# A change to a kernel

A Trainium2 kernel in Tile. Each change is traced through the code before it is run; then its result is given, and at the end why.

## The inputs

From the reference program:

~~~python
kernel_name = 'mk_conv_seq_d2_conv_nchw128_84f03d'
~~~

The reference program's inputs, by name, type and shape:

~~~text
x: float32 [4, 128, 64, 64]
L0_conv_norm_w: float32 [128]
L0_conv_norm_b: float32 [128]
L0_conv_qkv_w: float32 [384, 128]
L0_conv_qkv_b: float32 [384]
L0_conv_proj_w: float32 [128, 128]
L0_conv_proj_b: float32 [128]
L1_conv_w1: float32 [128, 128, 3, 3]
L1_conv_alpha1: float32 [1]
L1_conv_gamma1: float32 [128]
L1_conv_beta1: float32 [128]
L1_conv_w2: float32 [128, 128, 3, 3]
L1_conv_alpha2: float32 [1]
L1_conv_gamma2: float32 [128]
L1_conv_beta2: float32 [128]
~~~

## The kernel

This version passes the check below. Parts that the changes do not touch are left out, as marked.

~~~python
import math
from contextlib import ExitStack
import concourse.bass as bass
import concourse.tile as tile
from concourse import mybir
from concourse.masks import make_identity
from concourse._compat import with_exitstack
F32 = mybir.dt.float32
AF = mybir.ActivationFunctionType
ALU = mybir.AluOpType
AX = mybir.AxisListType
PSUM = bass.MemoryType.PSUM
P = 128
GROUP = 16
HEADS = 4
D = 32
TAPS = 9
FB = 512
EPS = 1e-5
QN, QP = -4.0, 3.0
SPLIT = 1.5 * 2.0**15
ROUND = 1.5 * 2.0**23
F32R = mybir.dt.float32r
I32 = mybir.dt.int32
LIMIT = 1e12
# ... lines 26 to 51 left out
def _fast(tc, x, norm_w, norm_b, qkv_wt, qkv_b, proj_wt, proj_b,
          w1, alpha1, gamma1, beta1, w2, alpha2, gamma2, beta2, out, outer):
    flag = outer.enter_context(tc.tile_pool(name="flag", bufs=1))
    cnt = flag.tile([1, 1], I32, name="cnt")
    with ExitStack() as ctx:
        ctx.enter_context(tc.manual_schedule())
        _fast_body(ctx, tc, x, norm_w, norm_b, qkv_wt, qkv_b, proj_wt, proj_b,
                   w1, alpha1, gamma1, beta1, w2, alpha2, gamma2, beta2, out, cnt)
    return tc.nc.values_load(cnt[0:1, 0:1], min_val=0, max_val=P)
def _fast_body(ctx, tc, x, norm_w, norm_b, qkv_wt, qkv_b, proj_wt, proj_b,
               w1, alpha1, gamma1, beta1, w2, alpha2, gamma2, beta2, out, cnt):
    nc = tc.nc
    B, C, H, W = x.shape
    assert C == P and W == 64
    N = H * W
    RB = FB // W
    NB = N // FB
    NK = N // P
    KB = FB // P
    SCALE = D ** -0.5
    PW = W + 2
    const = ctx.enter_context(tc.tile_pool(name="const", bufs=1))
    small = ctx.enter_context(tc.tile_pool(name="small", bufs=2))
    def column(v, name):
        t = const.tile([P, 1], F32, name=name)
        nc.gpsimd.dma_start(out=t, in_=v.rearrange("(c o) -> c o", o=1))
        return t
    gavg = const.tile([P, P], F32, name="gavg")
# ... lines 80 to 85 left out
    mhalf = const.tile([P, 1], F32, name="mhalf")
    nc.gpsimd.memset(mhalf, -0.5)
    ones = const.tile([P, D], F32, name="ones")
    nc.gpsimd.memset(ones, 1.0)
    worst = const.tile([P, FB // D], F32, name="worst")
    nc.gpsimd.memset(worst, 0.0)
    nw, nb = column(norm_w, "nw"), column(norm_b, "nb")
    wqkv = const.tile([P, 3 * P], F32, name="wqkv")
    nc.gpsimd.dma_start(out=wqkv, in_=qkv_wt)
    bkq = const.tile([P, 2], F32, name="bkq")
    nc.gpsimd.dma_start(out=bkq[:, 0:1], in_=qkv_b[P : 2 * P].rearrange("(c o) -> c o", o=1))
    nc.gpsimd.dma_start(out=bkq[:, 1:2], in_=qkv_b[0:P].rearrange("(c o) -> c o", o=1))
    bv = const.tile([P, P], F32, name="bv")
    nc.gpsimd.dma_start(out=bv, in_=qkv_b[2 * P : 3 * P].partition_broadcast(P))
    wp = const.tile([P, P], F32, name="wp")
# ... lines 101 to 104 left out
    def rsqrt_eps(var, name):
        r = small.tile([P, 1], F32, name=name, tag="rs")
        nc.vector.tensor_scalar(r, var, EPS, None, ALU.add)
        nc.gpsimd.tensor_tensor(r, r, mhalf, ALU.pow)
        return r
    dram = ctx.enter_context(tc.tile_pool(name="dram", bufs=1, space=bass.MemoryType.DRAM))
    wq = [const.tile([P, TAPS, P], F32R, name="wq0")]
    wqd = dram.tile([P, TAPS, P], F32, name="wqd")
    alpha_s = []
    gfac = 1.0 / math.sqrt(float(P * P * TAPS) * QP)
    def quant_tasks(pool):
        tasks = []
        for i, (w, alpha) in enumerate(((w1, alpha1), (w2, alpha2))):
            al = const.tile([P, 1], F32, name=f"al{i}")
            nc.gpsimd.dma_start(out=al, in_=alpha.partition_broadcast(P))
            t = {n: const.tile([P, 1], F32, name=f"{n}{i}")
                 for n in ("ag", "a_s", "a_c", "a_h", "a_l", "inv", "ninv")}
            alpha_s.append(t["a_s"])
            def scalars(al=al, t=t):
                nc.vector.tensor_scalar(t["ag"], al, gfac, None, ALU.mult)
                nc.vector.tensor_tensor(t["a_s"], al, t["ag"], ALU.subtract)
                nc.vector.tensor_tensor(t["a_s"], t["ag"], t["a_s"], ALU.add)
                nc.vector.tensor_scalar(t["a_c"], t["a_s"], 4097.0, None, ALU.mult)
                nc.vector.tensor_tensor(t["a_h"], t["a_c"], t["a_s"], ALU.subtract)
                nc.vector.tensor_tensor(t["a_h"], t["a_c"], t["a_h"], ALU.subtract)
                nc.vector.tensor_tensor(t["a_l"], t["a_s"], t["a_h"], ALU.subtract)
                nc.vector.reciprocal(t["inv"], t["a_s"])
                nc.vector.tensor_scalar(t["ninv"], t["inv"], -1.0, None, ALU.mult)
                yield
            tasks.append(scalars)
            for c in range(3):
                def taps(i=i, c=c, w=w, t=t):
                    tk, tq = (pool.tile([P, 2, FB], F32, name=f"t{n}{i}{c}", tag=n) for n in "kq")
# ... lines 138 to 165 left out
    kpool = ctx.enter_context(tc.tile_pool(name="kpool", bufs=NB + 1))
    pss = ctx.enter_context(tc.tile_pool(name="pss", bufs=3, space=PSUM))
    psa = ctx.enter_context(tc.tile_pool(name="psa", bufs=2, space=PSUM))
    y0 = [dram.tile([P, N], F32, name=f"y0_{b}") for b in range(B)]
    BR = 2 * RB
    KW = (BR + 2) * PW
    att = ExitStack()
    vpool = att.enter_context(tc.tile_pool(name="vpool", bufs=NB + 1))
    qpool = att.enter_context(tc.tile_pool(name="qpool", bufs=2))
    stage = att.enter_context(tc.tile_pool(name="stage", bufs=1))
    xpool = att.enter_context(tc.tile_pool(name="xpool", bufs=3))
    ppool = att.enter_context(tc.tile_pool(name="ppool", bufs=9))
    rpool = att.enter_context(tc.tile_pool(name="rpool", bufs=1))
    sums = att.enter_context(tc.tile_pool(name="sums", bufs=2))
    wpool = att.enter_context(tc.tile_pool(name="wpool", bufs=1))
    def stack_tile(name):
        return kpool.tile([P, KW], F32R, name=name, tag="k")
    def f32(t):
        return t.bitcast(F32)
    def x_chunk(b, j):
        return x[b].rearrange("c h w -> c (h w)")[:, j * FB : (j + 1) * FB]
    def load_x(b, j):
        t = xpool.tile([P, FB], F32, name=f"x{b}_{j}", tag="x")
        nc.sync.dma_start(out=t, in_=x_chunk(b, j))
        return t
    norm = {}
    def norm_parts(b, st):
        mv = small.tile([P, 2], F32, name=f"mv{b}", tag="mv")
        mean = small.tile([P, 1], F32, name=f"mean{b}", tag="mean")
        dv = small.tile([P, 1], F32, name=f"dv{b}", tag="dv")
        gm = {}
        def zero():
            nc.vector.bn_aggr(mv, st.rearrange("p j s -> p (j s)"))
        def one():
            gm[0] = psa.tile([P, FB], F32, name=f"gm{b}", tag="a")
            nc.tensor.matmul(gm[0][:, 0:1], gavg, mv[:, 0:1], start=True, stop=True)
        def two():
            nc.vector.tensor_tensor(dv, mv[:, 0:1], gm[0][:, 0:1], ALU.subtract)
            nc.vector.scalar_tensor_tensor(dv, dv, dv, mv[:, 1:2], ALU.mult, ALU.add)
            nc.vector.tensor_copy(mean, gm[0][:, 0:1])
        def three():
            gm[1] = psa.tile([P, FB], F32, name=f"gv{b}", tag="a")
            nc.tensor.matmul(gm[1][:, 0:1], gavg, dv, start=True, stop=True)
        def four():
            r = rsqrt_eps(gm[1][:, 0:1], f"gr{b}")
            a = small.tile([P, 1], F32, name=f"ga{b}", tag="ga")
            nc.vector.tensor_tensor(a, r, nw, ALU.mult)
            c = small.tile([P, 1], F32, name=f"gc{b}", tag="gc")
            nc.vector.scalar_tensor_tensor(c, mean, a, nb, ALU.mult, ALU.subtract)
            wn = wpool.tile([P, 3 * P], F32, name=f"wn{b}", tag="wn")
            nc.vector.tensor_scalar(wn, wqkv, a, None, ALU.mult)
            cb = wpool.tile([P, P], F32, name=f"cb{b}", tag="cb")
            nc.vector.tensor_copy(cb, c.to_broadcast([P, P]))
            norm[b] = [wn, c, cb]
        def five():
            wn, c, cb = norm[b]
            gm[2] = psa.tile([P, FB], F32, name=f"gb{b}", tag="a")
            nc.tensor.matmul(gm[2][:, 0:1], wqkv[:, P : 2 * P], c, start=True, stop=True)
            nc.tensor.matmul(gm[2][:, 1:2], wqkv[:, 0:P], c, start=True, stop=True)
        def six():
            b2 = wpool.tile([P, 2], F32, name=f"b2_{b}", tag="b2")
            nc.vector.tensor_tensor(b2, bkq, gm[2][:, 0:2], ALU.subtract)
            norm[b][1] = b2
        def five_v():
            gm[3] = psa.tile([P, FB], F32, name=f"gw{b}", tag="a")
            nc.tensor.matmul(gm[3][:, 0:P], norm[b][2], wqkv[:, 2 * P : 3 * P],
                             start=True, stop=True)
        def six_v():
            bvn = wpool.tile([P, P], F32, name=f"bvn{b}", tag="bvn")
            nc.vector.tensor_tensor(bvn, bv, gm[3][:, 0:P], ALU.subtract)
            norm[b][2] = bvn
# ... lines 237 to 239 left out
    def keep_warm(count):
        t = psa.tile([P, FB], F32, name=f"idle{count}", tag="a")
        for _ in range(count):
            nc.tensor.matmul(t[:, 0:P], gavg, gavg, start=True, stop=True)
    def banded(out, w, x):
        for c in range(HEADS):
            cs = slice(c * D, (c + 1) * D)
            nc.tensor.matmul(out[cs, :], w[:, cs], x, start=True, stop=True)
    def project_parts(b, j, xin, start=False):
        for u, n, shape in ((kd, "kd", [2, P, FB]), (qd, "qd", [2, P, FB]), (vd, "vd", [P, FB])):
            if (b, j) not in u:
                u[b, j] = dram.tile(shape, F32, name=f"{n}{b}_{j}")
        ps = {}
        def bank(what):
            if start and what != "v":
                t = pss.tile([P, 2, FB], F32, name=f"p{what}{b}_{j}", tag="s")
                return t[:, 0, :]
            return psa.tile([P, FB], F32, name=f"p{what}{b}_{j}", tag="a")
        def staged(n, what):
            if start:
                t = ppool.tile([P, HEADS, FB], F32, name=f"{what}st{b}_{j}", tag="p")[:, :n, :]
            else:
                tag = "kq"[j % 2] if what == "q" and b == 0 else what
                t = stage.tile([P, n, FB], F32, name=f"{what}st{b}_{j}", tag=tag)
            return t
        halves = [slice(i * FB // 2, (i + 1) * FB // 2) for i in range(2)]
        def mm(what, o, i):
            if i == 0:
                ps[what] = bank(what)
            cs = halves[i]
            banded(ps[what][:, cs], norm[b][0][:, o : o + P], xin()[:, cs])
        def parts(what, o, dst):
            t = staged(2, what)
            bias = norm[b][1][:, o : o + 1]
            hi, lo = (t[:, i, :].bitcast(F32R) for i in range(2))
            nc.scalar.activation(hi, ps[what], AF.Identity, bias=bias)
            nc.vector.scalar_tensor_tensor(lo, ps[what], bias, t[:, 0, :], ALU.add, ALU.subtract)
            if start and j == 0:
                direct(what, t)
            else:
                (nc.sync if start else nc.gpsimd).dma_start(out=dst[b, j].rearrange("s p n -> p s n"), in_=t)
        def mmv(i):
            if i == 0:
                ps["v"] = bank("v")
            for i in range(i * KB // 2, (i + 1) * KB // 2):
                banded(ps["v"][:, i * P : (i + 1) * P], xin()[:, i * P : (i + 1) * P],
                       norm[b][0][:, 2 * P : 3 * P])
        def evac_v():
            if b == 0:
                v = vs[b, j] = vpool.tile([P, KB, P], F32, name=f"v{b}_{j}", tag="v")
                v = v.rearrange("p i f -> p (i f)")
            else:
                v = staged(1, "v")[:, 0, :]
            nc.vector.tensor_tensor(v.rearrange("p (i f) -> p i f", f=P),
                                    ps["v"].rearrange("p (i f) -> p i f", f=P),
                                    norm[b][2].unsqueeze(1).to_broadcast([P, KB, P]), ALU.add)
            if b > 0:
                nc.gpsimd.dma_start(out=vd[b, j], in_=v)
        return dict(k=(lambda: mm("k", P, 0), lambda: mm("k", P, 1), lambda: parts("k", 0, kd)),
                    q=(lambda: mm("q", 0, 0), lambda: mm("q", 0, 1), lambda: parts("q", 1, qd)),
                    v=(lambda: mmv(0), lambda: mmv(1), evac_v))
    def k_tile(b, j):
        ks[b, j] = stack_tile(f"k{b}_{j}")[:, : 2 * FB].rearrange("p (g n) -> p g n", n=FB)
        return ks[b, j]
    def q_tile(b, j):
        qs[b, j] = qpool.tile([P, 2, 2, FB], F32R, name=f"q{b}_{j}", tag="q")
        return qs[b, j]
    def direct(what, t):
        u = k_tile(0, 0) if what == "k" else q_tile(0, 0)
        engines = (nc.sync, nc.gpsimd) if what == "k" else (nc.scalar, nc.sync, nc.gpsimd)
        for g in range(2):
            for c, s in enumerate((0, 2, 1, 3)):
                i, part = divmod(s, 2)
                h = 2 * g + i
                src = t[h * D : (h + 1) * D, :, :]
                eng = engines[(4 * g + c) % len(engines)]
                if what == "k":
                    eng.dma_start(out=f32(u)[s * D : (s + 1) * D, g, :], in_=src[:, part, :])
                else:
                    eng.dma_start(out=f32(u)[s * D : (s + 1) * D, g, :, :], in_=src)
    def load_k(b, j):
        k = k_tile(b, j)
        for s in range(4):
            i, part = divmod(s, 2)
            src = kd[b, j][part].rearrange("(g i d) n -> i d g n", i=2, d=D)
            nc.sync.dma_start(out=f32(k)[s * D : (s + 1) * D, :, :], in_=src[i])
    def load_v(b, j):
        v = vs[b, j] = vpool.tile([P, KB, P], F32, name=f"v{b}_{j}", tag="v")
        nc.sync.dma_start(out=v.rearrange("p i f -> p (i f)"), in_=vd[b, j])
    def load_q(b, j):
        q = q_tile(b, j)
        src = qd[b, j].rearrange("s (g i d) n -> i g d s n", i=2, d=D)
        for s in range(4):
            for g in range(2):
                nc.sync.dma_start(out=f32(q)[s * D : (s + 1) * D, g, :, :], in_=src[s // 2, g])
    blocks = [(b, qb) for b in range(B) for qb in range(NB)]
    pts, acc, rsum, msum = {}, {}, {}, {}
    MOVED = (4, 9, 14, 19, 24, 28)
    def scores(pair):
# ... lines 339 to 341 left out
        q, k = qs[b, qb], ks[b, kt // KB]
        c0 = (kt % KB) * P
        if half == 0:
            pts[step] = ppool.tile([P, HEADS, FB], F32, name=f"p{n}_{kt}", tag="p")
        s = pss.tile([P, 2, FB], F32, name=f"s{n}_{kt}_{half}", tag="s")
        for part in range(2):
            for i in range(2):
                r = slice(64 * i, 64 * (i + 1))
                nc.tensor.matmul(s[:, i, :], k[r, half, c0 : c0 + P], q[r, half, part, :],
                                 start=(part == 0), stop=(part == 1))
        nc.scalar.activation(pts[step][:, 2 * half : 2 * half + 2, :], s, AF.Exp, scale=SCALE)
    def weights(step, half):
        n, kt = divmod(step, NK)
        v = vs[blocks[n][0], kt // KB]
        pt = pts[step]
        if kt == 0 and half == 0:
            acc[n] = psa.tile([P, FB], F32, name=f"acc{n}", tag="a")
        cs = slice(half * FB // 2, (half + 1) * FB // 2)
        for h in range(HEADS):
            nc.tensor.matmul(acc[n][h * D : (h + 1) * D, cs], v[:, kt % KB, h * D : (h + 1) * D],
                             pt[:, h, cs], start=(kt == 0 and half == 0),
                             stop=(kt == NK - 1 and half == 1))
        if half == 0:
            return
        if kt in MOVED:
            if kt == MOVED[0]:
                msum[n] = rpool.tile([P, HEADS, FB], F32, name=f"rm{n}", tag="rm")
                nc.gpsimd.dma_start(out=msum[n], in_=pt)
            else:
                nc.gpsimd.dma_start(out=msum[n], in_=pt, accum_op=ALU.add)
        elif kt == 1:
            rsum[n] = sums.tile([P, HEADS, FB], F32, name=f"r{n}", tag="r")
# ... lines 374 to 376 left out
    def finish_parts(n):
        b, qb = blocks[n]
        av = rpool.tile([P, FB], F32, name=f"av{n}", tag="av")
        rc = rpool.tile([P, FB], F32, name=f"rc{n}", tag="rc")
        t = {}
        def copy():
            nc.scalar.copy(av, acc[n])
        def total(r, first, end, cs=slice(0, FB)):
            if "l" not in t:
                t["l"] = psa.tile([P, FB], F32, name=f"l{n}", tag="a")
            for h in range(HEADS):
                nc.tensor.matmul(t["l"][h * D : (h + 1) * D, cs], ones, r[:, h, cs],
                                 start=first, stop=end)
        def merge():
            nc.gpsimd.dma_start(out=rsum[n], in_=msum[n], accum_op=ALU.add)
        def evacuate():
            t["ls"] = stage.tile([P, FB], F32, name=f"ls{n}", tag="ls")
            nc.scalar.copy(t["ls"], t["l"])
        def sums(i):
            total(rsum[n], True, True, slice(i * FB // 2, (i + 1) * FB // 2))
            if i == 1:
                evacuate()
        def sums_at_once():
            total(msum[n], True, False)
            total(rsum[n], False, True)
            evacuate()
            for j in range(4):
                cs = slice(j * P, (j + 1) * P)
                nc.vector.reciprocal(rc[:, cs], t["ls"][:, cs])
            weigh()
        def bounds():
            most = [small.tile([P, 1], F32, name=f"most{i}") for i in range(2)]
            for u, m in zip((t["ls"], rc), most):
                nc.vector.tensor_reduce(m, u, AX.X, ALU.max)
                nc.vector.tensor_tensor(worst[:, 0:1], worst[:, 0:1], m, ALU.add)
        def spread():
            t["lq"] = rpool.tile([P, FB // D], F32, name=f"lq{n}", tag="lq")
            nc.sync.dma_start(out=t["lq"], in_=t["ls"][0:P:D, :])
        def invert():
            t["rq"] = rpool.tile([P, FB // D], F32, name=f"rq{n}", tag="rq")
            nc.vector.reciprocal(t["rq"], t["lq"])
            t["rd"] = dram.tile([HEADS, FB], F32, name=f"rd{n}")
            nc.sync.dma_start(out=t["rd"].rearrange("h (j c) -> (h j) c", c=FB // D), in_=t["rq"])
            nc.vector.tensor_tensor(worst, worst, t["lq"], ALU.add)
            nc.vector.tensor_tensor(worst, worst, t["rq"], ALU.add)
        def gather():
            nc.sync.dma_start(out=rc, in_=t["rd"].unsqueeze(1).to_broadcast([HEADS, D, FB]))
        def weigh():
            nc.vector.tensor_tensor(av, av, rc, ALU.mult)
        def residual():
            t["x"] = load_x(b, qb)
        def project():
            t["o"] = psa.tile([P, FB], F32, name=f"po{n}", tag="a")
            banded(t["o"], wp, av)
        def store():
            nc.vector.scalar_tensor_tensor(t["x"], t["o"], bp, t["x"], ALU.add, ALU.add)
            nc.gpsimd.dma_start(out=y0[b][:, qb * FB : (qb + 1) * FB], in_=t["x"])
        return dict(copy=copy, merge=merge, sums=sums, sums_at_once=sums_at_once, bounds=bounds,
                    spread=spread, invert=invert, gather=gather,
                    weigh=weigh, residual=residual, project=project, store=store)
    def band_tile(name):
        return stack_tile(name).rearrange("p (r w) -> p r w", w=PW)
    def border(t, g):
        nc.gpsimd.memset(f32(t)[:, :, 0:1], 0.0)
        nc.gpsimd.memset(f32(t)[:, :, W + 1 : W + 2], 0.0)
        r0, r1 = g * BR - 1, g * BR + BR + 1
        if r0 < 0:
            nc.gpsimd.memset(f32(t)[:, 0, 1 : 1 + W], 0.0)
        if r1 > H:
            nc.gpsimd.memset(f32(t)[:, BR + 1, 1 : 1 + W], 0.0)
        lo, hi = max(r0, 0), min(r1, H)
        return f32(t)[:, lo - r0 : hi - r0, 1 : 1 + W], lo, hi
    def split(t, name):
        hi, lo = band_tile(f"hi{name}"), band_tile(f"lo{name}")
        nc.vector.tensor_copy(hi, f32(t))
        nc.vector.tensor_tensor(lo, f32(t), f32(hi), ALU.subtract)
        return hi, lo
    raw, ready = {}, {}
    def load_band(b, g):
        raw[b, g] = t = band_tile(f"t0_{b}_{g}")
        inner, lo, hi = border(t, g)
        nc.sync.dma_start(out=inner, in_=y0[b].rearrange("p (h w) -> p h w", w=W)[:, lo:hi, :])
    def split_band(b, g):
        ready[0, b, g] = split(raw[b, g], f"0_{b}_{g}")
    halves = [ppool.tile([P, HEADS, FB], F32, name=f"xh{i}", tag="p") for i in range(2)]
    for j in range(NB):
        eng = (nc.sync, nc.scalar)[j % 2]
        eng.dma_start(out=halves[j // 4][:, j % 4, :], in_=x_chunk(0, j))
    table = const.tile([P, 1], F32, name="table")
    nc.scalar.activation(table, mhalf, AF.Exp)
    keep_warm(32)
    st = small.tile([P, NB, 6], F32, name="st0", tag="st")
    for j in range(NB):
        nc.vector.bn_stats(st[:, j, :], halves[j // 4][:, j % 4, :])
    zero, one, two, three, four, five, six, five_v, six_v = norm_parts(0, st)
    zero()
    one()
# ... lines 474 to 480 left out
    def first_chunk(j, what, start):
        return project_parts(0, j, lambda: halves[j // 4][:, j % 4, :], start)[what]
    def load_kv(b, j):
        load_k(b, j)
        load_v(b, j)
# ... lines 486 to 495 left out
    def fetch(b, j):
        xin[b, j] = load_x(b, j)
    def schedule(n, before):
        b, qb = blocks[n]
        todo = []
        ends = [p for p in range(2 * NK - 2) if (2 * n * NK + p) % 3 == 2]
        two = b + 1 < B and qb in ((3, 4, 5) if b == 0 else (2, 3))
        def at_half(p, f):
            todo.append((p, f))
        def add(kt, f):
            todo.append((2 * kt + 1, f))
        def visit(i, first, second, evacuate=None, split=True):
            at_half(ends[i], first)
            e = ends[i + 1 if split else i]
            at_half(e, second)
            if evacuate:
                at_half(e + 1, evacuate)
            return e
        if before:
            add(1, before["merge"])
            e = visit(5 if two or n == 1 else 6, lambda: before["sums"](0), lambda: before["sums"](1),
                      split=not two and n != 1)
            at_half(e + 2, before["spread"])
            at_half(e + 8, before["invert"])
# ... lines 520 to 524 left out
        if n + 1 < len(blocks):
            add(22 if n == 0 else 14, lambda: load_q(*blocks[n + 1]))
        if n == 0:
            for i, what, j in ((0, "k", 5), (2, "v", 4), (4, "k", 6), (6, "v", 5), (8, "k", 7),
                               (10, "q", 1), (12, "v", 6), (14, "v", 7)):
                visit(i, *first_chunk(j, what, False), split=False)
                if what == "k":
                    at_half(ends[i] + 5, lambda j=j: load_k(0, j))
# ... lines 533 to 535 left out
        if n == 1:
            for i, j in zip((1, 3, 8, 10, 12, 14), range(2, NB)):
                if j > 3:
                    at_half(ends[i - 5], lambda j=j: fetch(0, j))
                visit(i, *project_parts(0, j, lambda j=j: xin[0, j])["q"], split=False)
        qn = qb if b else qb - 1
        if b + 1 < B:
            if qn == 1:
                st = small.tile([P, NB, 6], F32, name=f"st{b + 1}", tag="st")
                for j in range(NB):
                    add(3 * j // 2, lambda j=j: fetch(b + 1, j))
                    add(3 * j // 2 + 3, lambda j=j: nc.vector.bn_stats(st[:, j, :], xin[b + 1, j]))
                late[b] = norm_parts(b + 1, st)
                add(15, late[b][0])
                for i in (0, 1):
# ... lines 551 to 557 left out
            if b == 0:
                chunks = {2: (), 3: (0, 1), 4: (2, 3), 5: (4, 5), 6: (6,), 7: (7,)}
            else:
                chunks = {1: (), 2: (0, 1), 3: (2, 3), 4: (4,), 5: (5,), 6: (6,), 7: (7,)}
            for i, j in enumerate(chunks.get(qb, ())):
                p = project_parts(b + 1, j, lambda j=j: xin[b + 1, j])
                if not two:
                    for what, i in dict(k=1, q=10, v=13).items():
                        visit(i, *p[what])
                    continue
                for what, e in (dict(k=3, q=7, v=9) if i == 0 else dict(k=11, q=13, v=15)).items():
                    visit(e, *p[what], split=False)
                if i == 1:
                    add(8, lambda j=j: fetch(b + 1, j))
# ... lines 572 to 582 left out
        elif 0 < b and qb == 0:
            for kt in (3, 12, 17, 22, 26) + ((29,) if b == 1 else ()):
                add(kt, lambda: next(pieces))
        if n == len(blocks) - 1:
# ... lines 587 to 591 left out
        return sorted(todo, key=lambda t: t[0])
    pieces = (piece for task in quant_tasks(stage) for piece in task())
    steps = len(blocks) * NK
    at = {"pair": 0, "half": 0}
    todo, parts = [], {}
    def side(p):
        while todo and todo[0][0] <= p:
            todo.pop(0)[1]()
    def run_scores(count):
        for _ in range(min(count, 2 * steps - at["pair"])):
            scores(at["pair"])
            at["pair"] += 1
    def run_weights(count):
        for _ in range(min(count, 2 * steps - at["half"])):
            n, p = divmod(at["half"], 2 * NK)
            if p == 0:
                assert not todo
                todo[:] = schedule(n, parts.get(n - 1))
            weights(*divmod(at["half"], 2))
            at["half"] += 1
            if p == 2 * NK - 3:
                parts[n] = finish_parts(n)
            if p == 2 * NK - 1:
                parts[n]["copy"]()
            else:
                side(p)
    run_scores(3)
    while at["half"] < 2 * steps:
        run_scores(3)
        run_weights(3)
    bandlist = [(b, g) for b in range(B) for g in range(H // BR)]
    def conv(parts, ps, j, w):
        hi, lo = parts
        r0 = j * RB
        n = 0
        for part in (hi, lo):
            for tap in range(TAPS):
                kh, kw = divmod(tap, 3)
                nc.tensor.matmul(ps.rearrange("p (r w) -> p r w", w=W), w[:, tap, :],
                                 part[:, r0 + kh : r0 + kh + RB, kw : kw + W],
                                 start=(n == 0), stop=(n == 2 * TAPS - 1))
                n += 1
    def conv_tile(i, b, g):
        return pss.tile([P, 2, FB], F32, name=f"c{i}_{b}_{g}", tag="s")
    early = [conv_tile(0, *bandlist[m]) for m in range(2)]
    last = parts[len(blocks) - 1]
    conv(ready[0, 0, 0], early[0][:, 0, :], 0, wq[0])
    last["residual"]()
    conv(ready[0, 0, 0], early[0][:, 1, :], 1, wq[0])
    split_band(*bandlist[2])
    load_band(*bandlist[3])
    last["sums_at_once"]()
    conv(ready[0, 0, 1], early[1][:, 0, :], 0, wq[0])
    conv(ready[0, 0, 1], early[1][:, 1, :], 1, wq[0])
    last["project"]()
    last["store"]()
    last["bounds"]()
    att.close()
    mid = ctx.enter_context(tc.tile_pool(name="mid", bufs=1))
    cv = [mid.tile([P, N], F32, name=f"cv{b}") for b in range(B)]
    raw_w = mid.tile([P, TAPS, P], F32, name="raw_w")
    wq.append(mid.tile([P, TAPS, P], F32R, name="wq1"))
    a_q, a_g, a_n = ([small.tile([P, 1], F32, name=f"{n}{i}") for i in range(2)]
                     for n in ("aq", "ag_", "an"))
    for i in range(2):
        nc.vector.tensor_tensor(a_q[i], alpha_s[i], alpha_s[i], ALU.mult)
        nc.vector.tensor_tensor(a_g[i], alpha_s[i], bn[i][0], ALU.mult)
        nc.vector.tensor_scalar(a_n[i], a_g[i], -1.0, None, ALU.mult)
    def batch_norm(i, st):
        mv = small.tile([P, 2], F32, name=f"bmv{i}", tag="mv")
        nc.vector.bn_aggr(mv, st)
        r = small.tile([P, 1], F32, name=f"br{i}", tag="rs")
        nc.vector.tensor_scalar(r, mv[:, 1:2], a_q[i], EPS, ALU.mult, ALU.add)
        nc.gpsimd.tensor_tensor(r, r, mhalf, ALU.pow)
        na = small.tile([P, 1], F32, name=f"bn{i}", tag="dv")
        nc.vector.tensor_tensor(na, r, a_n[i], ALU.mult)
        c = small.tile([P, 1], F32, name=f"bc{i}", tag="gc")
        nc.vector.scalar_tensor_tensor(c, mv[:, 0:1], na, bn[i][1], ALU.mult, ALU.add)
        a = small.tile([P, 1], F32, name=f"ba{i}", tag="ga")
        nc.vector.tensor_tensor(a, r, a_g[i], ALU.mult)
        return a, c
    def layer(i, prepare, done):
        st = mid.tile([P, B * NB, 6], F32, name=f"st{i}")
        end = mid.tile([P, 15], F32, name=f"end{i}")
        nc.gpsimd.memset(end[:, 0:1], float((B * NB - 2) * FB))
        for m, (b, g) in enumerate(bandlist[:-1]):
            ps = done[m] if m < len(done) else conv_tile(i, b, g)
            for j in range(2):
                if m >= len(done):
                    conv(ready[i, b, g], ps[:, j, :], j, wq[i])
            prepare(m)
            for j in range(2):
                c = 2 * g + j
                nc.vector.bn_stats(st[:, b * NB + c, :], ps[:, j, :])
                nc.scalar.copy(cv[b][:, c * FB : (c + 1) * FB], ps[:, j, :])
        nc.vector.bn_aggr(end[:, 1:3], st.rearrange("p j s -> p (j s)")[:, : 6 * B * NB - 12])
        nc.vector.tensor_scalar(end[:, 2:3], end[:, 2:3], float((B * NB - 2) * FB), None, ALU.mult)
        b, g = bandlist[-1]
        for j in range(2):
            ps = psa.tile([P, FB], F32, name=f"c{i}_last{j}", tag="a")
            conv(ready[i, b, g], ps, j, wq[i])
            c = 2 * g + j
            nc.vector.bn_stats(end[:, 3 + 6 * j : 9 + 6 * j], ps)
            nc.scalar.copy(cv[b][:, c * FB : (c + 1) * FB], ps)
        prepare(len(bandlist) - 1)
        keep_warm(10)
        return batch_norm(i, end)
    def count_bad():
        big = small.tile([P, 1], F32, name="big")
        nc.vector.tensor_reduce(big, worst, AX.X, ALU.max)
        bad = small.tile([P, 1], F32, name="bad")
        nc.vector.tensor_scalar(bad, big, LIMIT, None, ALU.is_gt)
        nbad = psa.tile([P, FB], F32, name="nbad", tag="a")
        nc.tensor.matmul(nbad[0:1, 0:1], bad, ones[:, 0:1], start=True, stop=True)
        nc.vector.tensor_copy(cnt, nbad[0:1, 0:1])
    def first(m):
        if m == 5:
            count_bad()
        if m == 2:
            nc.sync.dma_start(out=raw_w, in_=wqd)
        if m == 6:
            nc.vector.tensor_copy(wq[1], raw_w)
        if 0 < m < len(bandlist) - 3:
            load_band(*bandlist[m + 3])
        if m + 2 < len(bandlist) and m > 0:
            split_band(*bandlist[m + 2])
    a1, c1 = layer(0, first, early)
    def relu_rows(b, g, t, r0, r1):
        inner, lo, hi = t["inner"]
        a, e = max(r0 + g * BR - 1, lo), min(r1 + g * BR - 1, hi)
        nc.scalar.activation(inner[:, a - lo : e - lo, :],
                             cv[b].rearrange("p (h w) -> p h w", w=W)[:, a:e, :], AF.Relu,
                             bias=c1, scale=a1)
        nc.vector.tensor_copy(t["hi"][:, r0:r1, :], f32(t["t"])[:, r0:r1, :])
        nc.vector.tensor_tensor(t["lo"][:, r0:r1, :], f32(t["t"])[:, r0:r1, :],
                                f32(t["hi"])[:, r0:r1, :], ALU.subtract)
    def relu_band(b, g, pieces=((0, BR + 2),)):
        t = {n: band_tile(f"{n}1_{b}_{g}") for n in ("t", "hi", "lo")}
        t["inner"] = border(t["t"], g)
        for r0, r1 in pieces:
            relu_rows(b, g, t, r0, r1)
        ready[1, b, g] = t["hi"], t["lo"]
    b0, g0 = bandlist[0]
    t = {n: band_tile(f"{n}1_{b0}_{g0}") for n in ("t", "hi", "lo")}
    t["inner"] = border(t["t"], g0)
    hi_inner, lo_row, hi_row = border(t["hi"], g0)
    for r0, r1 in ((0, RB + 2), (RB + 2, BR + 2)):
        a, e = max(r0 + g0 * BR - 1, lo_row), min(r1 + g0 * BR - 1, hi_row)
        for dst in (hi_inner.bitcast(F32R), t["inner"][0]):
            nc.scalar.activation(dst[:, a - lo_row : e - lo_row, :],
                                 cv[b0].rearrange("p (h w) -> p h w", w=W)[:, a:e, :], AF.Relu,
                                 bias=c1, scale=a1)
        nc.vector.tensor_tensor(t["lo"][:, r0:r1, :], f32(t["t"])[:, r0:r1, :],
                                f32(t["hi"])[:, r0:r1, :], ALU.subtract)
    ready[1, b0, g0] = t["hi"], t["lo"]
    relu_band(*bandlist[1])
    HN = N // 4
    res = {}
    def load_res(b, i):
        if b < B - 1:
            t = mid.tile([P, HN], F32, name=f"res{b}_{i}")
        else:
            t = f32(stack_tile(f"res{b}_{i}"))[:, :HN]
        res[b, i] = t
        nc.sync.dma_start(out=t, in_=y0[b][:, i * HN : (i + 1) * HN])
    def second(m):
        if m + 2 < len(bandlist):
            relu_band(*bandlist[m + 2])
        if m < 4 * B - 4:
            load_res(m // 4, m % 4)
# ... lines 762 to 764 left out
    for b in range(B):
        for j in range(4):
            for p in range(2 if b == j == 0 else 1):
                n = HN // 2 if b == j == 0 else HN
                y = res[b, j][:, p * n : (p + 1) * n]
                cs = slice(j * HN + p * n, j * HN + (p + 1) * n)
                nc.vector.scalar_tensor_tensor(y, cv[b][:, cs], a2, y, ALU.mult, ALU.add)
                nc.scalar.activation(y, y, AF.Relu, bias=c2)
                eng = nc.sync if j % 2 == 0 else nc.scalar
                eng.dma_start(out=out[b].rearrange("c h w -> c (h w)")[:, cs], in_=y)
@with_exitstack
def _general(
    ctx: ExitStack,
    tc: tile.TileContext,
    x: bass.AP,
# ... lines 780 to 794 left out
):
    nc = tc.nc
    B, C, H, W = x.shape
    assert C == P and W == 64
    N = H * W
    RB = FB // W
    NB = N // FB
    NK = N // P
    SCALE = D ** -0.5
    const = ctx.enter_context(tc.tile_pool(name="const", bufs=1))
    small = ctx.enter_context(tc.tile_pool(name="small", bufs=2))
    xp = [const.tile([P, H + 2, W + 2], F32, name=f"xp{b}") for b in range(B)]
    def rows(t, r, n):
        return t[:, 1 + r : 1 + r + n, 1 : 1 + W]
    def zero_border(eng, t):
        eng.memset(t[:, 0, :], 0.0)
        eng.memset(t[:, H + 1, :], 0.0)
        eng.memset(t[:, 1 : H + 1, 0:1], 0.0)
        eng.memset(t[:, 1 : H + 1, W + 1 : W + 2], 0.0)
    Q = H // 4
    for b in range(B):
        for j in range(4):
            eng = nc.sync if b or j % 2 == 0 else nc.scalar
            eng.dma_start(out=rows(xp[b], j * Q, Q), in_=x[b, :, j * Q : (j + 1) * Q, :])
    def column(v, name):
        t = const.tile([P, 1], F32, name=name)
        nc.gpsimd.dma_start(out=t, in_=v.rearrange("(c o) -> c o", o=1))
        return t
    ident = const.tile([P, P], F32, name="ident")
    make_identity(nc, ident)
    gavg = const.tile([P, P], F32, name="gavg")
# ... lines 826 to 831 left out
    mhalf = const.tile([P, 1], F32, name="mhalf")
    nc.gpsimd.memset(mhalf, -0.5)
    wqk = const.tile([P, 2, 2, 2, 64], F32, name="wqk")
    nc.gpsimd.memset(wqk, 0.0)
    bqk = const.tile([P, 2, 2], F32, name="bqk")
# ... lines 837 to 851 left out
    wv = const.tile([P, P], F32, name="wv")
    nc.gpsimd.dma_start(out=wv, in_=qkv_wt[:, 2 * P : 3 * P])
    bv = const.tile([P, P], F32, name="bv")
    nc.gpsimd.dma_start(out=bv, in_=qkv_b[2 * P : 3 * P].partition_broadcast(P))
    wp = const.tile([P, P], F32, name="wp")
# ... lines 857 to 862 left out
    def rsqrt_eps(var, name):
        r = small.tile([P, 1], F32, name=name, tag="rs")
        nc.vector.tensor_scalar(r, var, EPS, None, ALU.add)
        nc.gpsimd.tensor_tensor(r, r, mhalf, ALU.pow)
        return r
    wq = [const.tile([P, TAPS, P], F32, name=f"wq{i}") for i in range(2)]
    gfac = 1.0 / math.sqrt(float(P * P * TAPS) * QP)
    with tc.tile_pool(name="quant", bufs=1) as qp:
        for i, (w, alpha) in enumerate(((w1, alpha1), (w2, alpha2))):
            wr = qp.tile([P, TAPS, P], F32, name=f"wr{i}", tag="wr", bufs=2)
            nc.scalar.dma_start(out=wr, in_=w)
            al = small.tile([P, 1], F32, name=f"al{i}")
            nc.gpsimd.dma_start(out=al, in_=alpha.partition_broadcast(P))
            ag = small.tile([P, 1], F32, name=f"ag{i}")
            nc.vector.tensor_scalar(ag, al, gfac, None, ALU.mult)
            a_s = small.tile([P, 1], F32, name=f"a_s{i}")
            nc.vector.tensor_tensor(a_s, al, ag, ALU.subtract)
            nc.vector.tensor_tensor(a_s, ag, a_s, ALU.add)
            a_c = small.tile([P, 1], F32, name=f"a_c{i}")
            nc.vector.tensor_scalar(a_c, a_s, 4097.0, None, ALU.mult)
            a_h = small.tile([P, 1], F32, name=f"a_h{i}")
            nc.vector.tensor_tensor(a_h, a_c, a_s, ALU.subtract)
            nc.vector.tensor_tensor(a_h, a_c, a_h, ALU.subtract)
            a_l = small.tile([P, 1], F32, name=f"a_l{i}")
            nc.vector.tensor_tensor(a_l, a_s, a_h, ALU.subtract)
            inv = small.tile([P, 1], F32, name=f"inv{i}")
            nc.vector.reciprocal(inv, a_s)
            ninv = small.tile([P, 1], F32, name=f"ninv{i}")
            nc.vector.tensor_scalar(ninv, inv, -1.0, None, ALU.mult)
            q0 = qp.tile([P, TAPS, P], F32, name=f"q0{i}", tag="q0")
            nc.vector.tensor_scalar(q0, wr, inv, -8.0, ALU.mult, ALU.max)
            nc.vector.tensor_scalar(q0, q0, 8.0, None, ALU.min)
            qh = qp.tile([P, TAPS, P], F32, name=f"qh{i}", tag="qh")
            nc.vector.tensor_scalar(qh, q0, SPLIT, None, ALU.add)
            nc.vector.tensor_scalar(qh, qh, SPLIT, None, ALU.subtract)
            ql = qp.tile([P, TAPS, P], F32, name=f"ql{i}", tag="ql")
            nc.vector.tensor_tensor(ql, q0, qh, ALU.subtract)
            nc.vector.scalar_tensor_tensor(wr, qh, a_h, wr, ALU.mult, ALU.subtract)
            nc.vector.scalar_tensor_tensor(wr, qh, a_l, wr, ALU.mult, ALU.add)
            nc.vector.scalar_tensor_tensor(wr, ql, a_h, wr, ALU.mult, ALU.add)
# ... lines 903 to 905 left out
            nc.vector.tensor_scalar(q0, q0, ROUND, None, ALU.add)
            nc.vector.tensor_scalar(wq[i], q0, ROUND, a_s, ALU.subtract, ALU.mult)
    with ExitStack() as att:
        big = att.enter_context(tc.tile_pool(name="big", bufs=1))
        pex = att.enter_context(tc.tile_pool(name="pex", bufs=2))
        ps1 = att.enter_context(tc.tile_pool(name="ps1", bufs=1, space=PSUM))
        ps2 = att.enter_context(tc.tile_pool(name="ps2", bufs=2, space=PSUM))
        psa = att.enter_context(tc.tile_pool(name="psa", bufs=2, space=PSUM))
        va = big.tile([P, NK, 2, 3 * D], F32, name="va")
        nc.gpsimd.memset(va[:, :, :, D : 2 * D], 1.0)
        xn, qk = {}, {}
        def group_norm(b):
            st = small.tile([P, NB, 6], F32, name=f"st{b}", tag="st")
            for j in range(NB):
                nc.vector.bn_stats(st[:, j, :], rows(xp[b], j * RB, RB))
            mv = small.tile([P, 2], F32, name=f"mv{b}", tag="mv")
            nc.vector.bn_aggr(mv, st.rearrange("p j s -> p (j s)"))
            gm = psa.tile([P, FB], F32, name=f"gm{b}", tag="acc")
            nc.tensor.matmul(gm[:, 0:1], gavg, mv[:, 0:1], start=True, stop=True)
            mean = small.tile([P, 1], F32, name=f"mean{b}", tag="mean")
            nc.vector.tensor_copy(mean, gm[:, 0:1])
            dv = small.tile([P, 1], F32, name=f"dv{b}", tag="dv")
            nc.vector.tensor_tensor(dv, mv[:, 0:1], mean, ALU.subtract)
            nc.vector.tensor_tensor(dv, dv, dv, ALU.mult)
            nc.vector.tensor_tensor(dv, dv, mv[:, 1:2], ALU.add)
            gv = psa.tile([P, FB], F32, name=f"gv{b}", tag="acc")
            nc.tensor.matmul(gv[:, 0:1], gavg, dv, start=True, stop=True)
            r = rsqrt_eps(gv[:, 0:1], f"gr{b}")
            a = small.tile([P, 1], F32, name=f"ga{b}", tag="ga")
            nc.vector.tensor_tensor(a, r, nw, ALU.mult)
            c = small.tile([P, 1], F32, name=f"gc{b}", tag="gc")
            nc.vector.tensor_tensor(c, mean, a, ALU.mult)
            nc.vector.tensor_tensor(c, nb, c, ALU.subtract)
            xn[b] = big.tile([P, N], F32, name=f"xn{b}", tag="xn")
            for j in range(4):
# ... lines 941 to 945 left out
        def project_qk(b, pr):
            for t in range(2):
                dst = big.tile([P, N], F32, name=f"qk{t}_{b}_{pr}", tag=f"qk{t}{pr}")
                qk[b, pr, t] = dst
                for j in range(NB // 2):
                    ps = ps2.tile([P, 2, FB], F32, name=f"pqk{b}_{pr}_{t}_{j}", tag="s2")
# ... lines 952 to 964 left out
        def project_v(b):
            for g in range(NK // 4):
                ps = psa.tile([P, 4, P], F32, name=f"pv{b}_{g}", tag="acc")
# ... lines 968 to 980 left out
        def max_step(blk, s):
# ... lines 982 to 984 left out
            if s == 0:
                maxima[blk] = small.tile([P, 4, 2], F32, name=f"nmx{b}_{qb}_{pr}", tag="nmx")
            if kb == 0:
                maxima["part"] = small.tile([P, 2, NB], F32, name=f"mx{b}_{qb}_{pr}_{i}", tag="mx")
            mx = maxima["part"]
            ps = ps1.tile([P, 2, FB], F32, name=f"s1_{b}_{qb}_{pr}_{s}", tag="s1")
# ... lines 991 to 1001 left out
            if s == 4 * NB - 1:
                nmx = maxima.pop(blk)
                pm = psa.tile([P, FB], F32, name=f"pm{b}_{qb}_{pr}", tag="acc")
# ... lines 1005 to 1012 left out
        def exp_step(blk, kt):
            b, qb, pr = blk
            q, k = qk[b, pr, 0], qk[b, pr, 1]
            ps = ps2.tile([P, 2, FB], F32, name=f"s2_{b}_{qb}_{pr}_{kt}", tag="s2")
# ... lines 1017 to 1023 left out
            pt = pex.tile([P, 2, FB], F32, name=f"p_{b}_{qb}_{pr}_{kt}", tag="pt")
            nc.scalar.activation(pt, ps, AF.Exp, scale=SCALE)
            return pt
        def av_step(blk, kt, pt, acc):
            for h in range(2):
                nc.tensor.matmul(
                    acc[h * 64 : (h + 1) * 64, :],
                    va[:, kt, blk[2], h * D : h * D + 2 * D],
                    pt[:, h, :],
                    start=(kt == 0), stop=(kt == NK - 1),
                )
        attn = {}
        def finish(blk, acc):
            b, qb, pr = blk
            if pr == 0:
                attn[b, qb] = pex.tile([P, FB], F32, name=f"at{b}_{qb}", tag="at")
            at = attn[b, qb]
            av = pex.tile([P, FB], F32, name=f"av{b}_{qb}_{pr}", tag="av", bufs=1)
            nc.scalar.copy(av, acc)
            rc = pex.tile([P, FB], F32, name=f"rc{b}_{qb}_{pr}", tag="rc", bufs=1)
            def normalize(h, j):
                cs = slice(j * P, (j + 1) * P)
                vs, ss = (slice(0, D), slice(D, 2 * D)) if h == 0 else (slice(96, 128), slice(64, 96))
                nc.vector.reciprocal(rc[vs, cs], av[ss, cs])
                o = pr * 64 + h * D
                nc.vector.tensor_tensor(at[o : o + D, cs], av[vs, cs], rc[vs, cs], ALU.mult)
            def project():
                ps = psa.tile([P, FB], F32, name=f"po{b}_{qb}", tag="acc")
                nc.tensor.matmul(ps, wp, at, start=True, stop=True)
                xr = rows(xp[b], qb * RB, RB)
                nc.vector.scalar_tensor_tensor(
                    xr, ps.rearrange("p (r w) -> p r w", w=W), bp, xr, ALU.add, ALU.add)
# ... lines 1056 to 1067 left out
        for n, blk in enumerate(blocks):
# ... lines 1069 to 1073 left out
            acc = psa.tile([P, FB], F32, name=f"acc{n}", tag="acc")
# ... lines 1075 to 1092 left out
    mid = ctx.enter_context(tc.tile_pool(name="mid", bufs=1))
    outs = ctx.enter_context(tc.tile_pool(name="outs", bufs=3))
    psc = ctx.enter_context(tc.tile_pool(name="psc", bufs=6, space=PSUM))
    hp = [mid.tile([P, H + 2, W + 2], F32, name=f"hp{b}") for b in range(B)]
    for b in range(B):
        zero_border(nc.gpsimd, hp[b])
    def conv(b, j, src, w):
        ps = psc.tile([P, RB, W], F32, name="cv", tag="cv")
        for tap in range(TAPS):
            kh, kw = divmod(tap, 3)
            nc.tensor.matmul(ps, w[:, tap, :], src[:, j * RB + kh : j * RB + kh + RB, kw : kw + W],
                             start=(tap == 0), stop=(tap == TAPS - 1))
        return ps
    def batch_norm(i, st):
        mv = small.tile([P, 2], F32, name=f"bmv{i}", tag="mv")
        nc.vector.bn_aggr(mv, st.rearrange("p j s -> p (j s)"))
        r = rsqrt_eps(mv[:, 1:2], f"br{i}")
        a = small.tile([P, 1], F32, name=f"ba{i}", tag="ga")
        nc.vector.tensor_tensor(a, r, bn[i][0], ALU.mult)
        c = small.tile([P, 1], F32, name=f"bc{i}", tag="gc")
        nc.vector.tensor_tensor(c, mv[:, 0:1], a, ALU.mult)
        nc.vector.tensor_tensor(c, bn[i][1], c, ALU.subtract)
        return a, c
    st = mid.tile([P, B * NB, 6], F32, name="st1")
# ... lines 1117 to 1127 left out
    st = mid.tile([P, B * NB, 6], F32, name="st2")
# ... lines 1129 to 1135 left out
    for b in range(B):
        for j in range(4):
            y = outs.tile([P, Q, W], F32, name=f"y{b}_{j}", tag="y")
# ... lines 1139 to 1142 left out
_INS = ["x", "L0_conv_norm_w", "L0_conv_norm_b", "L0_conv_qkv_w", "L0_conv_qkv_b", "L0_conv_proj_w",
        "L0_conv_proj_b", "L1_conv_w1", "L1_conv_alpha1", "L1_conv_gamma1", "L1_conv_beta1",
        "L1_conv_w2", "L1_conv_alpha2", "L1_conv_gamma2", "L1_conv_beta2"]
_OUTS = [((4, 128, 64, 64), "float32")]
def kernel(**inputs):
# ... lines 1148 to 1154 left out
    for name in _INS:
# ... lines 1156 to 1162 left out
        args.append(nc.dram_tensor(f"in_{name}_dram", a.shape, _mybir.dt.from_np(a.dtype), kind="ExternalInput").ap())
    for i, (shape, dtype) in enumerate(_OUTS):
        dt = _mybir.dt.from_np(_np.dtype(dtype))
        args.append(nc.dram_tensor(f"out_{i}_dram", shape, dt, kind="ExternalOutput").ap())
# ... lines 1167 to 1172 left out
~~~

## The check

Each version is built for the chip and then run in the instruction-level simulator with its race detector on. The run must end, and the outputs must be finite and agree with the reference within bounds. A version can fail by a data race, a semaphore race, a deadlock, NaN or inf, wrong values, a read of memory that it has not written, or a refusal by the build. The simulator fills memory that was never written with NaN and refuses most reads of bytes that still belong to an earlier tile. Tile gives a tile its slot at its first write; tiles of one tag take their slots in the order in which the code first writes them, while other ready work may be reordered; a deadlock over slots is found when the kernel is built. The race detector takes semaphore waits and drains, with what follows from them, as order. Queue order serves between TensorE's matmuls and transposes, except in the row-tile case below; on another engine it does not order a compute instruction's write after an earlier compute instruction's read, whatever the distance. It also counts as data races, when nothing orders them, two engines on one PSUM bank and 32-partition quadrant, reads included; two matmuls from different row tiles of one tiling mode into one bank and quadrant; and two Pool instructions in which different Q7 cores both read or both write the same 16 partitions, the cores being counted from each operand's start partition. A wait on an engine's compute instruction covers its earlier compute instructions. Most reads of SBUF or PSUM bytes last written under another tensor's name are refused, padding included.

## Change 1, to the kernel above

~~~diff
--- before.py
+++ after.py
@@ -452,12 +452,34 @@
         nc.vector.tensor_tensor(lo, f32(t), f32(hi), ALU.subtract)
         return hi, lo
     raw, ready = {}, {}
+    bandlist = [(b, g) for b in range(B) for g in range(H // BR)]
+    BY_TWO = (set((3, 5, 7, 9, 11, 13)), set((2, 4, 6, 8, 10, 12, 14)))
+    def mixed(t, name):
+        t = f32(t)
+        outer, inner = (stack_tile(f"{n}{name}")[:, : BR * PW].rearrange("p (r w) -> p r w", w=PW)
+                        for n in ("vo", "vi"))
+        nc.vector.tensor_tensor(f32(outer), t[:, 0:BR, :], t[:, 2 : BR + 2, :], ALU.subtract)
+        odd, even = t[:, 1 : BR + 1 : 2, :], t[:, 2 : BR + 2 : 2, :]
+        nc.vector.tensor_tensor(f32(inner)[:, : BR // 2, :], odd, even, ALU.add)
+        nc.vector.tensor_tensor(f32(inner)[:, BR // 2 :, :], even, odd, ALU.subtract)
+        def part(n):
+            if n == "uo":
+                return stack_tile(f"{n}{name}")[:, : BR * PW].rearrange("p (r w) -> p r w", w=PW)
+            return upper.tile([P, BR, PW], F32R, name=f"{n}{name}", tag="u")
+        hi, lo = ([part(n + k) for k in "oi"] for n in "ul")
+        for u, v in zip(hi, (outer, inner)):
+            nc.scalar.copy(u, f32(v))
+        for u, v, w in zip(hi, (outer, inner), lo):
+            nc.vector.tensor_tensor(w, f32(v), f32(u), ALU.subtract)
+        return [(o[:, 0::2, :], i[:, : BR // 2, :], i[:, BR // 2 :, :], o[:, 1::2, :])
+                for o, i in (hi, lo)]
     def load_band(b, g):
         raw[b, g] = t = band_tile(f"t0_{b}_{g}")
         inner, lo, hi = border(t, g)
         nc.sync.dma_start(out=inner, in_=y0[b].rearrange("p (h w) -> p h w", w=W)[:, lo:hi, :])
     def split_band(b, g):
-        ready[0, b, g] = split(raw[b, g], f"0_{b}_{g}")
+        way = mixed if bandlist.index((b, g)) in BY_TWO[0] else split
+        ready[0, b, g] = way(raw[b, g], f"0_{b}_{g}")
     halves = [ppool.tile([P, HEADS, FB], F32, name=f"xh{i}", tag="p") for i in range(2)]
     for j in range(NB):
         eng = (nc.sync, nc.scalar)[j % 2]
@@ -619,7 +641,6 @@
     while at["half"] < 2 * steps:
         run_scores(3)
         run_weights(3)
-    bandlist = [(b, g) for b in range(B) for g in range(H // BR)]
     def conv(parts, ps, j, w):
         hi, lo = parts
         r0 = j * RB
@@ -649,8 +670,34 @@
     att.close()
     mid = ctx.enter_context(tc.tile_pool(name="mid", bufs=1))
     cv = [mid.tile([P, N], F32, name=f"cv{b}") for b in range(B)]
-    raw_w = mid.tile([P, TAPS, P], F32, name="raw_w")
     wq.append(mid.tile([P, TAPS, P], F32R, name="wq1"))
+    upper = ctx.enter_context(tc.tile_pool(name="upper", bufs=6))
+    wmix = mid.tile([P, 2, 3, P], F32R, name="wmix")
+    def mix_weights(i):
+        g0, g1, g2 = (f32(wq[i])[:, 3 * k : 3 * k + 3, :] for k in range(3))
+        h = f32(stack_tile(f"wsum{i}"))[:, : 3 * P].rearrange("p (t o) -> p t o", o=P)
+        nc.vector.tensor_tensor(h, g0, g2, ALU.add)
+        nc.vector.tensor_scalar(h, h, 0.5, None, ALU.mult)
+        for k, f in enumerate((0.5, -0.5)):
+            nc.vector.scalar_tensor_tensor(wmix[:, k, :, :], g1, f, h, ALU.mult, ALU.add)
+    def conv_by_two(parts, a, c, i):
+        for m, ps, w in ((1, a[0], wmix[:, 0, :, :]), (2, a[1], wmix[:, 1, :, :]),
+                         (0, c[0], wq[i][:, 0:3, :]), (3, c[1], wq[i][:, 6:9, :])):
+            n = 0
+            for part in parts:
+                for kw in range(3):
+                    nc.tensor.matmul(ps.rearrange("p (r w) -> p r w", w=W), w[:, kw, :],
+                                     part[m][:, :, kw : kw + W], start=(n == 0), stop=(n == 5))
+                    n += 1
+    def rows_of_two(a, c, y):
+        even, odd = (y.rearrange("p (r e w) -> p r e w", e=2, w=W)[:, :, e, :] for e in range(2))
+        a0, a1, c0, c1 = (u.rearrange("p (r w) -> p r w", w=W) for u in (*a, *c))
+        nc.scalar.copy(odd, a1)
+        nc.vector.tensor_tensor(even, odd, a0, ALU.add)
+        nc.vector.tensor_tensor(odd, a0, odd, ALU.subtract)
+        nc.vector.tensor_tensor(even, even, c0, ALU.add)
+        nc.vector.tensor_tensor(odd, odd, c1, ALU.subtract)
+    mix_weights(0)
     a_q, a_g, a_n = ([small.tile([P, 1], F32, name=f"{n}{i}") for i in range(2)]
                      for n in ("aq", "ag_", "an"))
     for i in range(2):
@@ -675,6 +722,21 @@
         end = mid.tile([P, 15], F32, name=f"end{i}")
         nc.gpsimd.memset(end[:, 0:1], float((B * NB - 2) * FB))
         for m, (b, g) in enumerate(bandlist[:-1]):
+            if m in BY_TWO[i]:
+                a = conv_tile(i, b, g)
+                a = [a[:, j, :] for j in range(2)]
+                if sorted(BY_TWO[i]).index(m) % 2:
+                    c = [psa.tile([P, FB], F32, name=f"c{i}_{b}_{g}{j}", tag="a") for j in "xy"]
+                else:
+                    c = pss.tile([P, 2, FB], F32, name=f"c{i}_{b}_{g}z", tag="s")
+                    c = [c[:, j, :] for j in range(2)]
+                conv_by_two(ready[i, b, g], a, c, i)
+                prepare(m)
+                y = cv[b][:, 2 * g * FB : (2 * g + 2) * FB]
+                rows_of_two(a, c, y)
+                for j in range(2):
+                    nc.vector.bn_stats(st[:, b * NB + 2 * g + j, :], y[:, j * FB : (j + 1) * FB])
+                continue
             ps = done[m] if m < len(done) else conv_tile(i, b, g)
             for j in range(2):
                 if m >= len(done):
@@ -705,12 +767,15 @@
         nc.tensor.matmul(nbad[0:1, 0:1], bad, ones[:, 0:1], start=True, stop=True)
         nc.vector.tensor_copy(cnt, nbad[0:1, 0:1])
     def first(m):
+        if m == 4:
+            count_bad()
         if m == 5:
-            count_bad()
-        if m == 2:
-            nc.sync.dma_start(out=raw_w, in_=wqd)
+            raw["w"] = f32(stack_tile("raw_w"))[:, : TAPS * P].rearrange("p (t o) -> p t o", o=P)
+            nc.sync.dma_start(out=raw["w"], in_=wqd)
         if m == 6:
-            nc.vector.tensor_copy(wq[1], raw_w)
+            nc.vector.tensor_copy(wq[1], raw["w"])
+        if m == 14:
+            mix_weights(1)
         if 0 < m < len(bandlist) - 3:
             load_band(*bandlist[m + 3])
         if m + 2 < len(bandlist) and m > 0:
@@ -726,6 +791,13 @@
         nc.vector.tensor_tensor(t["lo"][:, r0:r1, :], f32(t["t"])[:, r0:r1, :],
                                 f32(t["hi"])[:, r0:r1, :], ALU.subtract)
     def relu_band(b, g, pieces=((0, BR + 2),)):
+        if bandlist.index((b, g)) in BY_TWO[1]:
+            t = band_tile(f"t1_{b}_{g}")
+            inner, lo, hi = border(t, g)
+            nc.scalar.activation(inner, cv[b].rearrange("p (h w) -> p h w", w=W)[:, lo:hi, :],
+                                 AF.Relu, bias=c1, scale=a1)
+            ready[1, b, g] = mixed(t, f"1_{b}_{g}")
+            return
         t = {n: band_tile(f"{n}1_{b}_{g}") for n in ("t", "hi", "lo")}
         t["inner"] = border(t["t"], g)
         for r0, r1 in pieces:
~~~

### Trace

1. Hunks in order.
- `bandlist` moves up; `BY_TWO` and `mixed` are new. `mixed` takes three "k" tiles (vo, vi, uo) and three "u" tiles. `split_band` picks `mixed` for bands 3, 5, …, 13.
- The old `bandlist` line goes.
- `raw_w` leaves `mid`. Pool `upper` (6 bufs, tag "u") and `wmix` arrive, with `mix_weights`, `conv_by_two`, `rows_of_two` and `mix_weights(0)`.
- `layer` gets a branch using two `pss` tiles, or one `pss` and two `psa`.
- `first`: `count_bad` at m=4, the weight load at m=5 into a "k" tile, the copy at 6, `mix_weights(1)` at 14.
- `relu_band` gets a `mixed` branch for bands 2, 4, …, 14.

2. Names and shapes. B=4, H=64, BR=16, so there are 16 bands; PW=66, KW=18·66=1188, NB=8. `upper` is bound after `att.close()`. Is `mixed` called earlier? The printed early call is `split_band(*bandlist[2])`, and 2 is not in the first set. Band 3 is split in `first(1)`, after the pool opens. Bands 0 and 1 are split in unseen lines, but neither is in the set.

3. Algebra. Outer row r is t[r]−t[r+2], 16 rows: even rows give d0−d2, odd rows d1−d3. `odd` is rows 1,3,…,15 and `even` rows 2,4,…,16, eight each, so inner holds d1+d2, then d2−d1. `wmix` is (g0+g2)/2 ± g1/2. `conv_by_two` puts (d1+d2) with wmix[0] in a0, (d2−d1) with wmix[1] in a1, (d0−d2) with taps 0:3 in c0, and (d1−d3) with taps 6:9 in c1. Then `even` = a1+a0+c0 and `odd` = a0−a1−c1. These are y0 = d0g0+d1g1+d2g2 and y1 = d1g0+d2g1+d3g2. Signs agree, and `y` splits as 8·2·64 = 1024.

4. Precision. hi goes through an F32R write, and lo is v minus the hi read back, so the split stays self-consistent. The weights' rounding lines are unseen; `a_g` and `a_q` multiply alpha in afterwards, consistent with small integer weights whose half sums are short mantissas. The combination is a few fp32 additions. Nothing here points to a large error.

5. Unwritten bytes. `mixed` reads all 18 rows and 66 columns of t. `border` writes columns 0 and 65 and the missing edge rows; the DMA or the activation fills the rest. vo, vi, uo and the "u" tiles are written over all 16·66 elements before reading. raw["w"] is 1152 of 1188 elements: the DMA writes exactly those and `tensor_copy(wq[1], raw["w"])` reads exactly those. No padding is read.

6. "k" slots, 9 of them. Before `att.close()` nothing is added: hi/lo of bands 0, 1, 2 and raw2, raw3 make 8. `wsum0` follows the early convolutions, with hi2, lo2 and raw3 still needed. m=1: hi2, lo2, raw3, raw4, vo, vi, uo = 7. m=3: conv 3 precedes `first(3)`, so hi4, lo4, raw5, raw6, vo, vi, uo = 7. m=5 adds the weight tile: hi6, lo6, raw7, raw_w, raw8, vo, vi, uo = 8. m=6: uo7, raw_w, raw8, raw9, hi8, lo8 = 6. m=14: wsum1 with hi15, lo15. Layer 1, m=0: hi1, lo1, t, vo, vi, uo = 6; m=1: uo2 with t, hi, lo. Nine is never exceeded, and each recycled slot waits on instructions already written.

7. "u" slots: three per mixed band. Band 3's are read at m=3 before band 5's are written in `first(3)`. First writes follow tile order: uo, ui, then lo, li. Six slots cover two bands.

8. PSUM. `pss` is 3 tiles of 2 banks and `psa` 2 banks: all 8. In layer 0, m=3 (index 0) takes two pss tiles while m=2 may hold one; m=5 takes one pss and both psa. At m=4 `nbad` takes a psa slot, freed by the copy to `cnt`. m=13 is index 5, so psa; its reads precede `c0_last0` in the code. Layer 1, m=14 is index 6, so pss. No tile needs a slot freed only by later code.

9. Can two engines meet in a bank? ScalarE reads a1 while VectorE's first instruction reads a0; the two are separate banks, and that instruction also needs `odd`. c0 and c1 are read by VectorE alone. The Trainium skill's PSUM page allows a VectorE instruction one tensor input from PSUM; each line in `rows_of_two` has exactly one. The accumulation groups have a bank each, with `start=(n == 0)` and `stop=(n == 5)`: six matmuls into 512 fp32 columns.

10. Reuse of `cv`. Layer 1 at m runs `prepare(m)`, whose `relu_band(m+2)` reads bands m+1 to m+3; only bands below m have been overwritten. `rows_of_two` comes after `prepare`. The in-place `odd` updates carry read and write dependencies on named tiles, which Tile tracks with semaphores.

11. `wmix` rewrite. The last layer 0 use is band 13 at m=13; `mix_weights(1)` is at m=14. Band 15 uses `conv`. Layer 1 first uses `wmix` at m=2. wq[1] was filled at m=6. The VectorE write after TensorE reads is a tracked dependency on one tile.

12. Space after `att.close()`, bytes per partition: kpool 9·4768 = 42912, cv 65536, wq1 4608, upper 6·4224 = 25344, wmix 3072, res 12·4096 = 49152, st and end about 1.7 K, const and small about 10 K: roughly 202 K. The Trainium skill's SBUF page gives about 208 KiB usable. Some 10 KiB remain.

13. Legality. `wmix` and the "u" tiles are F32R, as `wq` and hi are. Moving operands are three-dimensional with a row step of 132 or 66 elements, partitions in dim 0. `scalar_tensor_tensor(wmix…, g1, f, h, MULT, ADD)` takes SBUF inputs from partition 0. bn_stats reads contiguous 512-element slices of `y`, written by the preceding VectorE lines; the slots 2g+j are those of the old path.

14. Weighing. No failure follows from the printed lines. The riskiest new access is the second `wmix` write against layer 0's matmuls, closed by `if m == 14: mix_weights(1)` after band 13 and by tracking on the one tile. The tightest count is 8 of 9 "k" slots at m=5. The forecast is a pass, with remaining doubt over slot handling.

Verdict before the run: it passes the check (chance of passing: 80 in 100).

### Result

The version passed the check. It also gave the right result on a Trainium2 chip.

## Why change 1 passed

A near version deadlocked:

~~~text
DeadlockException: Deadlock detected!
Tile nbad_26691 (needed by I-26692, InstMatmult from kernel.py::767) is waiting for a slot of tag 'a' of pool 'psa' (bufs=2); all of that tag's slots are held by c0_1_1x_26661, c0_1_1y_26662.
If the tiles on a line above must be live at the same time, raise bufs= for their tag or give some of them another tag.
  line 1238, in kernel: with _tile.TileContext(nc) as tc:
~~~

From that version to this one (the hunks that bear on the fault; 4 others are left out):

~~~diff
--- before.py
+++ after.py
@@ -768,11 +768,12 @@
         nc.vector.tensor_copy(cnt, nbad[0:1, 0:1])
     def first(m):
+        if m == 4:
+            count_bad()
         if m == 5:
-            count_bad()
-        if m == 2:
-            nc.sync.dma_start(out=raw_w, in_=wqd)
+            raw["w"] = f32(stack_tile("raw_w"))[:, : TAPS * P].rearrange("p (t o) -> p t o", o=P)
+            nc.sync.dma_start(out=raw["w"], in_=wqd)
         if m == 6:
-            nc.vector.tensor_copy(wq[1], raw_w)
-        if m == 7:
+            nc.vector.tensor_copy(wq[1], raw["w"])
+        if m == 14:
             mix_weights(1)
         if 0 < m < len(bandlist) - 3:
~~~

The place most likely to break is `psa`, with two slots of tag "a". In layer 0, m=5 is band (1,1), index 1 in sorted `BY_TWO[0]`, so its `c` takes both slots. `conv_by_two` writes them, `prepare(m)` runs next, and only then does `rows_of_two(a, c, y)` read them. Any "a" tile first written inside `prepare(5)` therefore needs a slot that only later code frees.

The near version called `count_bad()` at m=5. The message names exactly this: `nbad`, needed by I-26692, waits for tag 'a' of `psa` (bufs=2), held by `c0_1_1x` and `c0_1_1y`.

This version has `if m == 4:` before `count_bad()`. Band 4 is not in `BY_TWO[0]`, so its convolution uses a `pss` tile; m=3 is index 0 and uses `pss` too. `nbad` finds a slot, and the copy to `cnt` ends its use before `conv_by_two` at m=5. The kernel before the change could call it at m=5 because every band but the last there convolved into `pss`.

The deciding rule, two slots released only after their last readers, which here stand behind `nbad`'s copy in the order that `manual_schedule` fixes, comes from the code and the message. The near version gave no program, so nothing of it reached a chip; this version was right on one.

The trace in hindsight. Step 8 decided it: "m=5 takes one pss and both psa", with `nbad` placed at m=4 and freed by the copy to `cnt`. It did not spell out that `prepare(m)` sits between `conv_by_two` and `rows_of_two`, which is what makes m=4 matter.

Step 14 is false in "The tightest count is 8 of 9 "k" slots at m=5": `psa` is at 2 of 2 there, by step 8 itself. The "k" count of 8 recounts correctly, as does the sum in step 12.

Step 4 rests on left-out weight lines, and step 2 on unseen calls for bands 0 and 1. The pass settles the doubt over slot handling, and the right chip result bears out the algebra of step 3.

To carry over. When a convolution loop under `manual_schedule` starts holding every slot of a small PSUM tag across a callback, list each tile of that tag that the callback first writes at that trip, and move any such tile to a trip where a slot is free, raise `bufs`, or give it another tag.
